# A change to a kernel

A Trainium2 kernel in raw Bass. Each change is traced through the code before it is run; then its result is given, and at the end why.

## The inputs

The reference program's inputs, by name, type and shape:

~~~text
x: float32 [32, 64, 256]
ctx_2048: float32 [32, 64, 256]
L0_xattn_Wh: float32 [2, 128, 128]
L0_xattn_wg_w: float32 [256, 256]
L0_xattn_wo_w: float32 [256, 256]
L0_xattn_gn_gamma: float32 [256]
L0_xattn_gn_beta: float32 [256]
L0_ffn_gate_w: float32 [16, 256]
L0_ffn_w_gate: float32 [16, 176, 256]
L0_ffn_w_up: float32 [16, 176, 256]
L0_ffn_w_down: float32 [16, 256, 176]
L1_ffn_gate_w: float32 [16, 256]
L1_ffn_expert_up_w: float32 [16, 352, 256]
L1_ffn_expert_down_w: float32 [16, 256, 176]
L1_ffn_shared_up_w: float32 [704, 256]
L1_ffn_shared_down_w: float32 [256, 352]
~~~

## The kernel

This version passes the check below. Parts that the changes do not touch are left out, as marked.

~~~python
from contextlib import ExitStack
import numpy as np
import concourse.bass as bass
from concourse import mybir
F32 = mybir.dt.float32
F32R = mybir.dt.float32r
BF16 = mybir.dt.bfloat16
ALU = mybir.AluOpType
ACT = mybir.ActivationFunctionType
AX = mybir.AxisListType.X
P = 128
B, S, D = 32, 64, 256
TOK = B * S
NT = TOK // P
DK = D // P
BLK = 512
NBLK = TOK // BLK
TPB = BLK // P
E = 16
# ... lines 20 to 23 left out
ROWS = 16
HALF = P // ROWS
# ... lines 26 to 28 left out
HEADS, HD = 16, 16
RH = 2
PAIRS = HEADS // 2
VW = 2 * (HD + 1)
WCOLS = 3 * DK * P
LN_EPS, GN_EPS = 1e-5, 1e-3
# ... lines 35 to 40 stand in the diff
                             cbig_d, floor_d, out_d):
    w_d = (w0_d, w1_d)
    with ExitStack() as ctx:
        def sb(name, shape, dt=F32):
            return ctx.enter_context(nc.sbuf_tensor(name, shape, dt))
        def sem(name):
            return ctx.enter_context(nc.semaphore(name))
        x = sb("x", [P, NT, D])
        ident = sb("ident", [P, P])
        identb = sb("identb", [P, P], BF16)
        mean_var = sb("mean_var", [P, 4, NT, 2])
        var_eps = sb("var_eps", [P, 4, NT])
# ... lines 53 to 59 stand in the diff
        xT = big[:, 0:DK * TOK].rearrange("p (k n) -> p k n", k=DK)
        qT = big[:, DK * TOK:2 * DK * TOK].rearrange("p (k n) -> p k n", k=DK)
        keys = big[:, :].rearrange("p (g a n) -> p g a n", g=DK, a=2)
        ctxT = sb("ctxT", [P, DK, TOK])
        ctxV = sb("ctxV", [P, B, PAIRS, HD])
        val_buf = sb("val_buf", [P, B * PAIRS * VW])
        kT = val_buf[:, 0:DK * TOK].rearrange("p (k n) -> p k n", k=DK)
# ... lines 67 to 70 left out
        vt, gate, gate_g, gate_b, yn, wy, wyT = (pair_of(2 * D * n, D) for n in range(7))
        sg, sgc, h = (pair_of(2 * BLK * n, BLK) for n in range(3))
        ysb = pair_of(6 * BLK, BLK)
# ... lines 74 to 78 left out
        wh = until_values(RH * P).rearrange("p (h n) -> p h n", h=RH)
        wg = until_values(DK * D).rearrange("p (k n) -> p k n", k=DK)
# ... lines 81 to 83 left out
        dmask = until_values(RH * S)[0:S]
        dup = until_values(P)[0:S]
        decayed = until_values(RH * S)[0:S]
        attn = until_values(RH * S)[0:S]
        attn_diag = until_values(RH * P).rearrange("p (h n) -> p h n", h=RH)
        gn_stats = sb("gn_stats", [P, 2, 6])
        gn_mv = sb("gn_mv", [P, 2, 2])
        gn_ve = sb("gn_ve", [P, 2])
        gn_rstd = sb("gn_rstd", [P, 2])
        parity = sb("parity", [P, 2])
# ... lines 94 to 98 left out
        q_t = sb("q_t", [P, 2, DK, P])
        router = sb("router", [P, 2 * DK * E])
        router_hi = sb("router_hi", [P, 2 * DK * E], F32R)
        router_lo = sb("router_lo", [P, 2 * DK * E], F32R)
        z = sb("z", [P, TPB, E])
        ez = sb("ez", [P, TPB, E])
        zmax = sb("zmax", [P, TPB])
# ... lines 106 to 114 left out
        cwp = sb("cwp", [P, TPB, P], BF16)
        cwT = sb("cwT", [P, BLK], BF16)
        weights = sb("weights", [P, 2, E // HALF, BLK])
        one = sb("one", [P, BLK])
        w_raw = sb("w_raw", [P, RAW, WCOLS])
        sel = sb("sel", [P, E // HALF, P], BF16)
        w_hi = sb("w_hi", [P, 2, WCOLS], F32R)
        w_lo = sb("w_lo", [P, 2, WCOLS], F32R)
        h_hi = sb("h_hi", [P, 2, BLK], F32R)
        h_lo = sb("h_lo", [P, 2, BLK], F32R)
        psum = ctx.enter_context(nc.psum_tensor("psum", [P, 8, 512], F32))
# ... lines 126 to 138 stand in the diff
            proj_done, x_added = (sem(n) for n in (
                "v_done", "v_evac", "g_done", "g_relu", "gates_ready", "o_done", "gn_var", "gn_ready", "wy_ready",
                "wyT_done", "wyT_evac", "proj_done", "x_added"))
        router_split, logits_done, z_ready, ez_ready, cwp_ready, cwT_done, cwT_evac, weights_done, weights_ready = (
            sem(n) for n in ("router_split", "logits_done", "z_ready", "ez_ready", "cwp_ready", "cwT_done", "cwT_evac",
                             "weights_done", "weights_ready"))
        w_in = [sem(f"w_in{j}") for j in range(RAW)]
        up_hi, down_hi, up_split, down_split, gate_done, up_done, down_done = (
            sem(n) for n in ("up_hi", "down_hi", "up_split", "down_split", "gate_done", "up_done", "down_done"))
        silu_ready, sgc_ready, h_ready, h_hi_ready, h_lo_ready, y_evac, yT_done, y_added = (
            sem(n) for n in ("silu_ready", "sgc_ready", "h_ready", "h_hi_ready", "h_lo_ready", "y_evac",
                             "yT_done", "y_added"))
# ... lines 151 to 154 left out
        dve_chain, pool_chain, out_done = sem("dve_chain"), sem("pool_chain"), sem("out_done")
# ... lines 156 to 169 left out
        def piece_of(k):
            n = B // (PIECES * NBLK)
# ... lines 172 to 179 stand in the diff
        block = ctx.enter_context(nc.Block())
        @block.sync
        def _(sp):
            sp.dma_start(ident[:], identf_d).then_inc(ident_in, 16)
            for j in range(NBLK):
                sp.dma_start(x[:, TPB * j:TPB * (j + 1), :],
                             x_d[BLK * j:BLK * (j + 1), :].rearrange("(t p) d -> p t d", p=P)).then_inc(x_in[j], 16)
# ... lines 187 to 211 left out
        def _(pool):
            count = [0]
            def chain(ins):
                count[0] += 1
                ins.then_inc(pool_chain, 1)
# ... lines 217 to 225 stand in the diff
                pool.memset(cand[:, :, E + k:E + k + 1], 2.0 + k).then_inc(memset_done, 1)
            for k in range(8 - TOPG):
                pool.memset(gcand[:, :, GROUPS + k:GROUPS + k + 1], 2.0 + k).then_inc(memset_done, 1)
            pool.memset(cwp[:], 0.0).then_inc(memset_done, 1)
            pool.memset(one[:], 1.0).then_inc(memset_done, 1)
            for j in range(NBLK):
                norm_scale(0, j)
# ... lines 233 to 238 stand in the diff
                pool.tensor_tensor(gate_b[:, p], gate[:, p], beta, ALU.mult).then_inc(gates_ready, 1)
                pool.wait_ge(gn_var, t + 1)
                chain(pool.tensor_scalar(gn_ve[:, p:p + 1], gn_mv[:, p, 1:2], GN_EPS, None, ALU.add))
                pool.tensor_tensor(gn_rstd[:, p:p + 1], gn_ve[:, p:p + 1], minus_half[:, 0:1],
                                   ALU.pow).then_inc(gn_ready, 1)
            def split_up(n, s):
                q, r, up = s % 2, s % RAW, slice(0, 2 * DK * P)
# ... lines 246 to 253 left out
            def values_piece(b, k):
                a, piece = k % 2, PIECES * b + k // 2
                rows, at, seqs = slice(S * a, S * (a + 1)), a * (HD + 1), piece_of(piece)
                pool.wait_ge(vals_clear, piece + 1)
                pool.wait_ge(vals_in, 16)
                pool.tensor_copy(vals[rows, seqs, :, at:at + HD], ctxV[rows, seqs]).then_inc(vals_ready, 1)
# ... lines 260 to 273 stand in the diff
                            values_piece(b, m - 8)
                    over_steps(pool, layer, first, step)
                if layer == 0:
                    norm_scale(2, 0)
# ... lines 278 to 312 stand in the diff
            def router_exp(ln, j):
                act.wait_ge(z_ready, NBLK * (ln // 2) + j + 1)
                act.activation(ez[:], z[:], ACT.Exp).then_inc(ez_ready, 1)
# ... lines 316 to 334 stand in the diff
                    at_least(act, yT_done, NBLK * layer + b)
                    act.copy(ysb, psum[:, 6:8, :]).then_inc(y_evac, 1)
                for b, first in blocks(layer):
                    def step(n, m, s):
# ... lines 339 to 345 left out
                        act.activation(sg[:, q], bank[q], ACT.Silu).then_inc(silu_ready, 1)
                        at_least(act, down_done, n - 1)
# ... lines 348 to 383 stand in the diff
                    j = i - 2
                    act.wait_ge(pT_done, j + 1)
                    at_least(act, pv_done, j - 1)
                    act.copy(probsT[:, j % 2, 0:BLK], bank[2]).then_inc(pT_act, 1)
                if 1 <= i <= NT:
                    act.wait_ge(shifted, i)
# ... lines 390 to 396 stand in the diff
            count = [0]
            def chain(ins):
                count[0] += 1
                ins.then_inc(dve_chain, 1)
                dve.wait_ge(dve_chain, count[0])
            def norm_stats(ln, j):
                for t in range(TPB * j, TPB * (j + 1)):
                    last = dve.bn_stats(stats[:, t, :], x[:, t, :])
# ... lines 405 to 462 stand in the diff
            def low(ln, t):
# ... lines 464 to 476 stand in the diff
                dve.wait_ge(ez_ready, NBLK * layer + j + 1)
                chain(dve.tensor_reduce(zsum[:], ez[:], AX, ALU.add))
# ... lines 479 to 512 left out
            def router_parts(ln, j):
# ... lines 514 to 516 left out
                chain(dve.tensor_tensor(z[:], cw[:], parts[0], ALU.subtract))
# ... lines 518 to 523 stand in the diff
                for a in range(2):
                    rows, at = slice(S * a, S * (a + 1)), a * (HD + 1) + HD
                    last = dve.memset(vals[rows, seqs, :, at:at + 1], 1.0)
                last.then_inc(vals_clear, 1)
            def mixture(layer):
                def weight_of(b, m):
                    if not isinstance(m, int):
                        return weights[:, b % 2, 1]
                    return weights[:, b % 2, m // HALF_SLABS] if m < EXPERT_SLABS else one[:]
# ... lines 533 to 539 stand in the diff
                        if isinstance(m, int) and m == 1 and b > 0:
                            add_sum(b - 1)
                        dve.wait_ge(silu_ready, n + 1)
                        if isinstance(m, int) and m == 0:
                            dve.wait_ge(weights_ready, NBLK * layer + b + 1)
                        dve.tensor_tensor(sgc[:, q], sg[:, q], weight_of(b, m), ALU.mult).then_inc(sgc_ready, 1)
                        dve.wait_ge(up_done, n + 1)
                        dve.wait_ge(sgc_ready, n + 1)
                        dve.tensor_tensor(h[:, q], sgc[:, q], bank[2 + q], ALU.mult).then_inc(h_ready, 1)
                        dve.wait_ge(h_hi_ready, n + 1)
# ... lines 550 to 595 stand in the diff
                if i >= 2:
# ... lines 597 to 599 left out
                    dve.tensor_copy(probsT[:, j % 2, BLK:2 * BLK], bank[3]).then_inc(pT_dve, 1)
                if i < NT:
# ... lines 602 to 615 left out
                    dve.tensor_reduce(smax[:, i % 2], heads(i), AX, ALU.max).then_inc(smax_ready, 1)
                if i >= 2:
# ... lines 618 to 620 left out
                    chain(dve.reciprocal(orec[:, j % 2], o[:, :, HD]))
# ... lines 622 to 652 stand in the diff
                pe.matmul(bank[2 + n % 2], wh[:, hd, :], xT[:, hd, cols], start=True, stop=True).then_inc(q_done, 1)
                at_least(pe, k_evac, n - 1)
                pe.matmul(bank[4 + n % 2], wh[:, hd, :], ctxT[:, hd, cols], start=True, stop=True).then_inc(k_done, 1)
            pe.wait_ge(q_evac, RH * NBLK)
            pe.wait_ge(k_evac, RH * NBLK)
# ... lines 658 to 662 left out
            last.then_inc(ret_scores, 1)
            pe.wait_ge(ret_attn, 1)
            pe.matmul(bank[7][:, 0:RH * S], dup, attn, start=True, stop=True).then_inc(ret_dup, 1)
            for i in range(NT + 4):
                if 1 <= i <= NT:
# ... lines 668 to 687 stand in the diff
                    p = (i - 3) % 2
                    pe.wait_ge(wy_ready, i - 2)
# ... lines 690 to 692 left out
                    last.then_inc(wyT_done, 1)
                if 4 <= i:
                    p = (i - 4) % 2
                    pe.wait_ge(wyT_evac, i - 3)
                    at_least(pe, x_added, i - 5)
                    for k in range(DK):
# ... lines 699 to 738 stand in the diff
                        q, r = s % 2, s % RAW
# ... lines 740 to 752 left out
                    def down(n, s, start, stop):
# ... lines 754 to 759 left out
                                         start, stop)
# ... lines 761 to 777 stand in the diff
                            down(n - 1, s - 1, isinstance(m, int) and m == 1, False)
                        elif b > 0:
                            down(n - 1, s - 1, False, True)
# ... lines 781 to 794 stand in the diff
                                  skip_group_check=True)
                    for b in range(2):
                        for g in range(DK):
                            for j in range(4):
                                rows, q = slice(32 * j, 32 * (j + 1)), slice(S * b, S * (b + 1))
                                seq = slice(S * (2 * i + b), S * (2 * i + b + 1))
                                last = pe.matmul(bank[4 + j][q, 2 * S * g:2 * S * (g + 1)], q_t[rows, p, g, q],
# ... lines 802 to 807 stand in the diff
                    j = i - 2
                    p = j % 2
                    pe.wait_ge(vals_ready, 2 * PIECES * NBLK)
# ... lines 811 to 816 stand in the diff
                            last = pe.matmul(bank[1][S * b:S * (b + 1), VW * n:VW * (n + 1)], probsT[:, p, q],
                                             vals[:, 2 * j + b, n, :], start=True, stop=True)
                    last.then_inc(pv_done, 1)
                if 1 <= i <= NT:
# ... lines 821 to 825 left out
                    for n in range(PAIRS):
# ... lines 827 to 833 stand in the diff
    gam = (1.0 - f(2.0) ** (-5.0 - np.arange(RH, dtype=f))).astype(f)
    at = np.arange(S, dtype=f)
# ... lines 836 to 838 left out
    dmask = np.ascontiguousarray(decay.transpose(2, 0, 1).reshape(S, RH * S), f)
# ... lines 840 to 842 left out
    sel = np.zeros((P, E // HALF, P), f)
# ... lines 844 to 898 left out
~~~

## The check

Each version is built for the chip and then run in the instruction-level simulator with its race detector on. The run must end, and the outputs must be finite and agree with the reference within bounds. A version can fail by a data race, a semaphore race, a deadlock, NaN or inf, wrong values, a read of memory that it has not written, or a refusal by the build. The simulator fills memory that was never written with NaN and refuses most reads of bytes that still belong to an earlier tile.

## Change 1, to the kernel above

~~~diff
--- before.py
+++ after.py
@@ -35,6 +35,8 @@
 MASKED = -10000.0
 RAW, UNROLL = 4, 4
 PREP_STEPS = 13
+STATS_FROM = 9
+PREP_FROM = (8, 7)
 PIECES = 2
 def retention_mixture_layers(nc, x_d, ctxT_d, ctxV_d, wh_d, wg_d, wo_d, gamma_d, beta_d, router_d,
                              w0_d, w1_d, sel_d, identf_d, identb_d, dmask_d, dup_d, par_d,
@@ -53,7 +55,7 @@
         rstd = sb("rstd", [P, 4, NT])
         minus_half = sb("minus_half", [P, NT])
         stats = sb("stats", [P, NT, 6])
-        xn = sb("xn", [P, 2, D])
+        xn = sb("xn", [P, 2, 2, D])
         x_hi = sb("x_hi", [P, 2, DK, BLK], F32R)
         x_lo = sb("x_lo", [P, 2, DK, BLK], F32R)
         big = sb("big", [P, 4 * TOK])
@@ -126,13 +128,26 @@
         bank = [psum[:, i, :] for i in range(8)]
         prep_bank = bank[5]
         def tr_bank(ln, t):
-            return (bank[t % 2], prep_bank, bank[0], prep_bank)[ln][:, 0:D]
-        logits_at = prep_bank[:, D:D + TPB * E].rearrange("p (t e) -> p t e", t=TPB)
-        cwT_at = prep_bank.bitcast(BF16)[:, 0:BLK]
+            if ln == 0:
+                return bank[t % 2][:, 0:D]
+            if ln == 2:
+                return bank[0][:, 0:D]
+            return bank[0][:, D:2 * D] if (ln, t // TPB) == (3, 0) else prep_bank[:, 0:D]
+        def sum_bank(b):
+            return psum[:, 6:8, :] if b + 1 < NBLK else psum[:, 2:4, :]
+        def logits_at(ln, j):
+            at = bank[1] if (ln, j) == (3, 0) else prep_bank
+            return at[:, PAIRS * VW:PAIRS * VW + TPB * E].rearrange("p (t e) -> p t e", t=TPB)
+        def cwT_at(ln, j):
+            if (ln, j) == (3, 0):
+                return bank[0].bitcast(BF16)[:, BLK:2 * BLK]
+            return prep_bank.bitcast(BF16)[:, 0:BLK]
         x_in = [sem(f"x_in{j}") for j in range(NBLK)]
         ident_in, consts_in, ctx_in, attw_in, vals_in = (sem(n) for n in ("ident_in", "consts_in", "ctx_in", "attw_in", "vals_in"))
-        memset_done, var_ready, rstd_ready, xn_ready, tr_done, tr_hi, tr_evac = (
-            sem(n) for n in ("memset_done", "var_ready", "rstd_ready", "xn_ready", "tr_done", "tr_hi", "tr_evac"))
+        var_ready, rstd_ready, xn_ready, tr_done, tr_evac = (
+            [sem(f"{n}{ln}") for ln in range(4)]
+            for n in ("var_ready", "rstd_ready", "xn_ready", "tr_done", "tr_evac"))
+        memset_done, tr_hi = sem("memset_done"), sem("tr_hi")
         q_done, k_done, q_evac, k_evac, ret_scores, ret_attn, ret_dup, ret_diag = (
             sem(n) for n in ("q_done", "k_done", "q_evac", "k_evac", "ret_scores", "ret_attn", "ret_dup", "ret_diag"))
         v_done, v_evac, g_done, g_relu, gates_ready, o_done, gn_var, gn_ready, wy_ready, wyT_done, wyT_evac, \
@@ -172,8 +187,6 @@
             return slice(n * k, n * (k + 1))
         def preparation(layer, b, m):
             return (2 * layer + 1, b + 1) if isinstance(m, int) and m < PREP_STEPS and b + 1 < NBLK else None
-        def statistics_step(m):
-            return isinstance(m, int) and m == PREP_STEPS - 1
         def at_least(eng, semaphore, value):
             if not isinstance(value, int) or value > 0:
                 eng.wait_ge(semaphore, value)
@@ -217,9 +230,9 @@
                 pool.wait_ge(pool_chain, count[0])
             def norm_scale(ln, j):
                 t = slice(TPB * j, TPB * (j + 1))
-                pool.wait_ge(var_ready, NBLK * ln + j + 1)
+                pool.wait_ge(var_ready[ln], j + 1)
                 chain(pool.tensor_scalar(var_eps[:, ln, t], mean_var[:, ln, t, 1], LN_EPS, None, ALU.add))
-                pool.tensor_tensor(rstd[:, ln, t], var_eps[:, ln, t], minus_half[:, t], ALU.pow).then_inc(rstd_ready, 1)
+                pool.tensor_tensor(rstd[:, ln, t], var_eps[:, ln, t], minus_half[:, t], ALU.pow).then_inc(rstd_ready[ln], 1)
             chain(pool.memset(minus_half[:], -0.5))
             pool.memset(attn_diag, 0.0).then_inc(memset_done, 1)
             for k in range(8 - TOPK[1]):
@@ -233,6 +246,8 @@
             pool.wait_ge(attw_in, 16 * 7)
             for t in range(NT):
                 p = t % 2
+                if t in (PREP_FROM[0], PREP_FROM[0] + TPB):
+                    norm_scale(1, (t - PREP_FROM[0]) // TPB)
                 pool.wait_ge(g_relu, t + 1)
                 at_least(pool, wy_ready, t - 1)
                 pool.tensor_tensor(gate_g[:, p], gate[:, p], gamma, ALU.mult)
@@ -260,14 +275,12 @@
                 pool.wait_ge(vals_ready, 2 * PIECES * b + k + 1)
             split_up(0, 0)
             for layer in range(2):
-                for j in range(2):
-                    norm_scale(2 * layer + 1, j)
                 for b, first in blocks(layer):
                     def step(n, m, s):
                         if not (isinstance(n, int) and n == STEPS - 1):
                             split_up(n + 1, s + 1)
                         split_down(n, s)
-                        if statistics_step(m) and b + 2 < NBLK:
+                        if isinstance(m, int) and m == STATS_FROM + TPB - 1 and b + 2 < NBLK:
                             norm_scale(2 * layer + 1, b + 2)
                         if layer == 0 and isinstance(m, int) and 8 <= m < 8 + 2 * PIECES:
                             pool.wait_ge(down_split, n + 1)
@@ -278,35 +291,16 @@
                     for t in range(NT):
                         if t % TPB == 0 and t // TPB + 1 < NBLK:
                             norm_scale(2, t // TPB + 1)
+                        if t in (PREP_FROM[1], PREP_FROM[1] + TPB):
+                            norm_scale(3, (t - PREP_FROM[1]) // TPB)
                         pool.wait_ge(smax_ready, t + 1)
                         sc = probs[:, t % 2].rearrange("p (h k) -> p h k", h=HEADS)
                         mx = smax[:, t % 2].unsqueeze(2).broadcast_to([P, HEADS, S])
                         pool.tensor_tensor(sc, sc, mx, ALU.subtract).then_inc(shifted, 1)
         @block.scalar
         def _(act):
-            for t in range(NT):
-                act.wait_ge(tr_done, t + 1)
-                act.copy(xT[:, :, P * t:P * (t + 1)],
-                         tr_bank(0, t).rearrange("p (k n) -> p k n", k=DK)).then_inc(tr_evac, 1)
-            for n in range(RH * NBLK):
-                hd, j = n // NBLK, n % NBLK
-                act.wait_ge(q_done, n + 1)
-                act.copy(qT[:, hd, BLK * j:BLK * (j + 1)], bank[2 + n % 2]).then_inc(q_evac, 1)
-            for i in range(NT + 3):
-                if i < NT:
-                    act.wait_ge(v_done, i + 1)
-                    at_least(act, o_done, i - 1)
-                    act.copy(vt[:, i % 2], bank[i % 2][:, 0:D]).then_inc(v_evac, 1)
-                    act.wait_ge(g_done, i + 1)
-                    at_least(act, gates_ready, i - 1)
-                    act.activation(gate[:, i % 2], bank[2 + i % 2][:, 0:D], ACT.Relu).then_inc(g_relu, 1)
-                if i >= 3:
-                    j = i - 3
-                    act.wait_ge(wyT_done, j + 1)
-                    at_least(act, proj_done, j - 1)
-                    act.copy(wyT[:, j % 2], bank[4][:, 0:D]).then_inc(wyT_evac, 1)
             def high(ln, t):
-                act.wait_ge(tr_done, NT * ln + t + 1)
+                act.wait_ge(tr_done[ln], t + 1)
                 cols = slice(P * (t % TPB), P * (t % TPB + 1))
                 act.copy(x_hi[:, t // TPB % 2, :, cols],
                          tr_bank(ln, t).rearrange("p (k n) -> p k n", k=DK)).then_inc(tr_hi, 1)
@@ -316,19 +310,56 @@
             def combine_weights(ln, j):
                 act.wait_ge(cwT_done, NBLK * (ln // 2) + j + 1)
                 at_least(act, weights_done, NBLK * (ln // 2) + j)
-                act.copy(cwT[:], cwT_at).then_inc(cwT_evac, 1)
+                act.copy(cwT[:], cwT_at(ln, j)).then_inc(cwT_evac, 1)
             def spread_weights(ln, j):
                 act.wait_ge(weights_done, NBLK * (ln // 2) + j + 1)
                 act.copy(weights[:, j % 2], psum[:, 4:6, :]).then_inc(weights_ready, 1)
-            def keys_piece(b, k):
-                g, a, cols = k // 2, k % 2, slice(BLK * b, BLK * (b + 1))
-                act.activation(keys[:, g, a, cols], ctxT[:, g, cols], ACT.Copy,
-                               scale=parity[:, a:a + 1]).then_inc(keys_ready, 1)
+            def prepare(ln, j, m):
+                if 1 <= m < 1 + TPB:
+                    high(ln, TPB * j + m - 1)
+                if m == 5:
+                    router_exp(ln, j)
+                if m == 11:
+                    combine_weights(ln, j)
+                if m == 12:
+                    spread_weights(ln, j)
+            def prepare_rest(ln):
+                for m in range(11, PREP_STEPS):
+                    prepare(ln, 0, m)
             def up_high(n, s):
                 q, r, up = s % 2, s % RAW, slice(0, 2 * DK * P)
                 act.wait_ge(w_in[r], (n - r) * (16 // RAW) + 16)
                 at_least(act, up_done, n - 1)
                 act.copy(w_hi[:, q, up], w_raw[:, r, up]).then_inc(up_hi, 1)
+            for t in range(NT):
+                act.wait_ge(tr_done[0], t + 1)
+                act.copy(xT[:, :, P * t:P * (t + 1)],
+                         tr_bank(0, t).rearrange("p (k n) -> p k n", k=DK)).then_inc(tr_evac[0], 1)
+            for n in range(RH * NBLK):
+                hd, j = n // NBLK, n % NBLK
+                act.wait_ge(q_done, n + 1)
+                act.copy(qT[:, hd, BLK * j:BLK * (j + 1)], bank[2 + n % 2]).then_inc(q_evac, 1)
+            for i in range(NT + 3):
+                if i < NT:
+                    act.wait_ge(v_done, i + 1)
+                    at_least(act, o_done, i - 1)
+                    act.copy(vt[:, i % 2], bank[3][:, 0:D]).then_inc(v_evac, 1)
+                    act.wait_ge(g_done, i + 1)
+                    at_least(act, gates_ready, i - 1)
+                    act.activation(gate[:, i % 2], bank[2][:, 0:D], ACT.Relu).then_inc(g_relu, 1)
+                if i >= 3:
+                    j = i - 3
+                    act.wait_ge(wyT_done, j + 1)
+                    at_least(act, proj_done, j - 1)
+                    act.copy(wyT[:, j % 2], bank[4][:, 0:D]).then_inc(wyT_evac, 1)
+                if PREP_FROM[0] < i:
+                    prepare(1, 0, i - PREP_FROM[0] - 1)
+                if i == NT // 2:
+                    up_high(0, 0)
+            def keys_piece(b, k):
+                g, a, cols = k // 2, k % 2, slice(BLK * b, BLK * (b + 1))
+                act.activation(keys[:, g, a, cols], ctxT[:, g, cols], ACT.Copy,
+                               scale=parity[:, a:a + 1]).then_inc(keys_ready, 1)
             def mixture(layer):
                 def sum_to_sbuf(b, through):
                     act.wait_ge(down_done, through)
@@ -348,36 +379,19 @@
                         act.copy(w_hi[:, q, down], w_raw[:, r, down]).then_inc(down_hi, 1)
                         act.wait_ge(h_ready, n + 1)
                         act.copy(h_hi[:, q], h[:, q]).then_inc(h_hi_ready, 1)
-                        prep = preparation(layer, b, m)
-                        if prep:
-                            ln, j = prep
-                            if 1 <= m < 1 + TPB:
-                                high(ln, TPB * j + m - 1)
-                            if m == 5:
-                                router_exp(ln, j)
-                            if m == 11:
-                                combine_weights(ln, j)
-                            if m == 12:
-                                spread_weights(ln, j)
+                        if preparation(layer, b, m):
+                            prepare(*preparation(layer, b, m), m)
                         if layer == 0 and isinstance(m, int) and 7 <= m < 11:
                             keys_piece(b, m - 7)
                     over_steps(act, layer, first, step)
                 sum_to_sbuf(NBLK - 1, first + NM[layer])
-            def first_block(layer):
-                ln = 2 * layer + 1
-                for t in range(TPB):
-                    high(ln, t)
-                router_exp(ln, 0)
-                combine_weights(ln, 0)
-                spread_weights(ln, 0)
-            up_high(0, 0)
-            first_block(0)
+            prepare_rest(1)
             mixture(0)
             act.wait_ge(yT_done, NBLK)
             def queries(t):
-                act.wait_ge(tr_done, 2 * NT + t + 1)
+                act.wait_ge(tr_done[2], t + 1)
                 at_least(act, s_done, t - 1)
-                act.copy(q_t[:, t % 2], tr_bank(2, t).rearrange("p (k n) -> p k n", k=DK)).then_inc(tr_evac, 1)
+                act.copy(q_t[:, t % 2], tr_bank(2, t).rearrange("p (k n) -> p k n", k=DK)).then_inc(tr_evac[2], 1)
             queries(0)
             for i in range(NT + 2):
                 if i >= 2:
@@ -390,7 +404,9 @@
                     act.activation(probs[:, (i - 1) % 2], probs[:, (i - 1) % 2], ACT.Exp).then_inc(probs_ready, 1)
                 if i + 1 < NT:
                     queries(i + 1)
-            first_block(1)
+                if PREP_FROM[1] <= i:
+                    prepare(3, 0, i - PREP_FROM[1])
+            prepare_rest(3)
             mixture(1)
         @block.vector
         def _(dve):
@@ -405,58 +421,18 @@
                 chain(last)
                 for t in range(TPB * j, TPB * (j + 1)):
                     last = dve.bn_aggr(mean_var[:, ln, t, :], stats[:, t, :])
-                last.then_inc(var_ready, 1)
+                last.then_inc(var_ready[ln], 1)
+            def tile_stats(ln, t):
+                chain(dve.bn_stats(stats[:, t, :], x[:, t, :]))
+                last = dve.bn_aggr(mean_var[:, ln, t, :], stats[:, t, :])
+                if t % TPB == TPB - 1:
+                    last.then_inc(var_ready[ln], 1)
             def normalise(ln, t):
                 if t % TPB == 0:
-                    dve.wait_ge(rstd_ready, NBLK * ln + t // TPB + 1)
-                at_least(dve, tr_done, NT * ln + t - 1)
-                dve.tensor_scalar(xn[:, t % 2], x[:, t, :], mean_var[:, ln, t, 0:1], rstd[:, ln, t:t + 1],
-                                  ALU.subtract, ALU.mult).then_inc(xn_ready, 1)
-            for j in range(NBLK):
-                dve.wait_ge(x_in[j], 16)
-                norm_stats(0, j)
-                if j > 0:
-                    for t in range(TPB * (j - 1), TPB * j):
-                        normalise(0, t)
-            for t in range(NT - TPB, NT):
-                normalise(0, t)
-            for n in range(RH * NBLK):
-                hd, j = n // NBLK, n % NBLK
-                dve.wait_ge(k_done, n + 1)
-                dve.tensor_copy(kT[:, hd, BLK * j:BLK * (j + 1)], bank[4 + n % 2]).then_inc(k_evac, 1)
-            dve.wait_ge(ret_scores, 1)
-            dve.wait_ge(attw_in, 16 * 7)
-            chain(dve.tensor_tensor(decayed, bank[6][0:S, 0:RH * S], dmask, ALU.mult))
-            chain(dve.scalar_tensor_tensor(out=attn, in0=decayed, scalar=-1.0, in1=decayed, op0=ALU.mult, op1=ALU.max))
-            dve.tensor_scalar(attn, attn, 1.0, None, ALU.max).then_inc(ret_attn, 1)
-            dve.wait_ge(ret_dup, 1)
-            dve.wait_ge(memset_done, 1)
-            for a in range(2):
-                rows = slice(S * a, S * (a + 1))
-                last = dve.tensor_copy(attn_diag[rows, :, rows],
-                                       bank[7][rows, 0:RH * S].rearrange("p (h s) -> p h s", h=RH))
-            last.then_inc(ret_diag, 1)
-            for i in range(NT + 3):
-                if 1 <= i <= NT:
-                    j = i - 1
-                    p = j % 2
-                    dve.wait_ge(gn_ready, j + 1)
-                    chain(dve.tensor_scalar(yn[:, p], bank[p][:, D:2 * D], gn_mv[:, p, 0:1], gn_rstd[:, p:p + 1],
-                                            ALU.subtract, ALU.mult))
-                    dve.wait_ge(gates_ready, j + 1)
-                    at_least(dve, wyT_done, j - 1)
-                    chain(dve.tensor_tensor(wy[:, p], yn[:, p], gate_g[:, p], ALU.mult))
-                    dve.tensor_tensor(wy[:, p], wy[:, p], gate_b[:, p], ALU.add).then_inc(wy_ready, 1)
-                if i < NT:
-                    p = i % 2
-                    dve.wait_ge(o_done, i + 1)
-                    chain(dve.bn_stats(gn_stats[:, p, :], bank[p][:, D:2 * D]))
-                    at_least(dve, gn_ready, i - 1)
-                    dve.bn_aggr(gn_mv[:, p, :], gn_stats[:, p, :]).then_inc(gn_var, 1)
-                if i >= 3:
-                    j = i - 3
-                    dve.wait_ge(proj_done, j + 1)
-                    dve.tensor_tensor(x[:, j, :], x[:, j, :], bank[6 + j % 2][:, 0:D], ALU.add).then_inc(x_added, 1)
+                    dve.wait_ge(rstd_ready[ln], t // TPB + 1)
+                at_least(dve, tr_done[ln], t - 1)
+                dve.tensor_scalar(xn[:, ln % 2, t % 2], x[:, t, :], mean_var[:, ln, t, 0:1], rstd[:, ln, t:t + 1],
+                                  ALU.subtract, ALU.mult).then_inc(xn_ready[ln], 1)
             def split_routers():
                 chain(dve.tensor_copy(router_hi[:], router[:]))
                 dve.tensor_tensor(router_lo[:], router[:], router_hi[:], ALU.subtract).then_inc(router_split, 1)
@@ -464,13 +440,13 @@
                 dve.wait_ge(tr_hi, NT * (ln // 2) + t + 1)
                 part, cols = t // TPB % 2, slice(P * (t % TPB), P * (t % TPB + 1))
                 dve.tensor_tensor(x_lo[:, part, :, cols], tr_bank(ln, t).rearrange("p (k n) -> p k n", k=DK),
-                                  x_hi[:, part, :, cols].bitcast(F32), ALU.subtract).then_inc(tr_evac, 1)
+                                  x_hi[:, part, :, cols].bitcast(F32), ALU.subtract).then_inc(tr_evac[ln], 1)
             def over(a, n=E):
                 return a.unsqueeze(2).broadcast_to([P, TPB, n])
             def router_shift(ln, j):
                 dve.wait_ge(logits_done, NBLK * (ln // 2) + j + 1)
-                chain(dve.tensor_reduce(zmax[:], logits_at, AX, ALU.max))
-                dve.tensor_tensor(z[:], logits_at, over(zmax[:]), ALU.subtract).then_inc(z_ready, 1)
+                chain(dve.tensor_reduce(zmax[:], logits_at(ln, j), AX, ALU.max))
+                dve.tensor_tensor(z[:], logits_at(ln, j), over(zmax[:]), ALU.subtract).then_inc(z_ready, 1)
             scores = cand[:, :, 0:E]
             def router_softmax(ln, j):
                 layer = ln // 2
@@ -518,6 +494,68 @@
                 chain(dve.tensor_copy(parts[1], z[:]))
                 dve.tensor_tensor(parts[2], z[:], parts[1], ALU.subtract).then_inc(cwp_ready, 1)
             router_stages = (router_softmax, router_groups, router_choose, router_norm, router_parts)
+            def prepare(ln, j, m):
+                if 1 <= m < 1 + TPB:
+                    low(ln, TPB * j + m - 1)
+                if m < TPB:
+                    normalise(ln, TPB * j + m)
+                if m == 5:
+                    router_shift(ln, j)
+                for at, stage in enumerate(router_stages):
+                    if m == 6 + at:
+                        stage(ln, j)
+            for j in range(NBLK):
+                dve.wait_ge(x_in[j], 16)
+                norm_stats(0, j)
+                if j > 0:
+                    for t in range(TPB * (j - 1), TPB * j):
+                        normalise(0, t)
+            for t in range(NT - TPB, NT):
+                normalise(0, t)
+            for n in range(RH * NBLK):
+                hd, j = n // NBLK, n % NBLK
+                dve.wait_ge(k_done, n + 1)
+                dve.tensor_copy(kT[:, hd, BLK * j:BLK * (j + 1)], bank[4 + n % 2]).then_inc(k_evac, 1)
+            dve.wait_ge(consts_in, 16 * 6)
+            split_routers()
+            dve.wait_ge(memset_done, 13)
+            dve.wait_ge(ret_scores, 1)
+            dve.wait_ge(attw_in, 16 * 7)
+            chain(dve.tensor_tensor(decayed, bank[6][0:S, 0:RH * S], dmask, ALU.mult))
+            chain(dve.scalar_tensor_tensor(out=attn, in0=decayed, scalar=-1.0, in1=decayed, op0=ALU.mult, op1=ALU.max))
+            dve.tensor_scalar(attn, attn, 1.0, None, ALU.max).then_inc(ret_attn, 1)
+            dve.wait_ge(ret_dup, 1)
+            for a in range(2):
+                rows = slice(S * a, S * (a + 1))
+                last = dve.tensor_copy(attn_diag[rows, :, rows],
+                                       bank[7][rows, 0:RH * S].rearrange("p (h s) -> p h s", h=RH))
+            last.then_inc(ret_diag, 1)
+            for i in range(NT + 3):
+                if 1 <= i <= NT:
+                    j = i - 1
+                    p = j % 2
+                    dve.wait_ge(gn_ready, j + 1)
+                    chain(dve.tensor_scalar(yn[:, p], bank[p][:, 0:D], gn_mv[:, p, 0:1], gn_rstd[:, p:p + 1],
+                                            ALU.subtract, ALU.mult))
+                    dve.wait_ge(gates_ready, j + 1)
+                    at_least(dve, wyT_done, j - 1)
+                    chain(dve.tensor_tensor(wy[:, p], yn[:, p], gate_g[:, p], ALU.mult))
+                    dve.tensor_tensor(wy[:, p], wy[:, p], gate_b[:, p], ALU.add).then_inc(wy_ready, 1)
+                if i < NT:
+                    p = i % 2
+                    dve.wait_ge(o_done, i + 1)
+                    chain(dve.bn_stats(gn_stats[:, p, :], bank[p][:, 0:D]))
+                    at_least(dve, gn_ready, i - 1)
+                    dve.bn_aggr(gn_mv[:, p, :], gn_stats[:, p, :]).then_inc(gn_var, 1)
+                if i >= 3:
+                    j = i - 3
+                    dve.wait_ge(proj_done, j + 1)
+                    dve.tensor_tensor(x[:, j, :], x[:, j, :], bank[6 + j % 2][:, 0:D], ALU.add).then_inc(x_added, 1)
+                if PREP_FROM[0] - TPB <= i < PREP_FROM[0] + TPB:
+                    dve.wait_ge(x_added, i - 3)
+                    tile_stats(1, i - (PREP_FROM[0] - TPB))
+                if PREP_FROM[0] <= i:
+                    prepare(1, 0, i - PREP_FROM[0])
             def clear_values(piece):
                 seqs = piece_of(piece)
                 chain(dve.memset(vals[:, seqs], 0.0))
@@ -533,7 +571,7 @@
                 def add_sum(b):
                     dve.wait_ge(yT_done, NBLK * layer + b + 1)
                     xs = x[:, TPB * b:TPB * (b + 1), :].rearrange("p (k t) d -> p k (t d)", k=2)
-                    dve.tensor_tensor(xs, xs, psum[:, 6:8, :], ALU.add).then_inc(y_added, 1)
+                    dve.tensor_tensor(xs, xs, sum_bank(b), ALU.add).then_inc(y_added, 1)
                 for b, first in blocks(layer):
                     def step(n, m, s):
                         q = s % 2
@@ -550,46 +588,20 @@
                         at_least(dve, down_done, n - 1)
                         dve.tensor_tensor(h_lo[:, q], h[:, q], h_hi[:, q].bitcast(F32), ALU.subtract) \
                            .then_inc(h_lo_ready, 1)
-                        prep = preparation(layer, b, m)
-                        if prep:
-                            ln, j = prep
-                            if 1 <= m < 1 + TPB:
-                                low(ln, TPB * j + m - 1)
-                            if m < TPB:
-                                normalise(ln, TPB * j + m)
-                            if m == 5:
-                                router_shift(ln, j)
-                            for at, stage in enumerate(router_stages):
-                                if m == 6 + at:
-                                    stage(ln, j)
-                        if statistics_step(m) and b + 2 < NBLK:
-                            norm_stats(2 * layer + 1, b + 2)
+                        if preparation(layer, b, m):
+                            prepare(*preparation(layer, b, m), m)
+                        if isinstance(m, int) and 0 <= m - STATS_FROM < TPB and b + 2 < NBLK:
+                            tile_stats(2 * layer + 1, TPB * (b + 2) + m - STATS_FROM)
                         if layer == 0 and isinstance(m, int) and 6 <= m < 6 + PIECES:
                             clear_values(PIECES * b + m - 6)
                     over_steps(dve, layer, first, step)
+                if layer == 0:
+                    norm_stats(2, 0)
+                    for t in range(2):
+                        normalise(2, t)
                 add_sum(NBLK - 1)
                 dve.wait_ge(y_added, NBLK * (layer + 1))
-            def first_block(layer):
-                ln = 2 * layer + 1
-                norm_stats(ln, 0)
-                for t in range(TPB):
-                    normalise(ln, t)
-                    if t >= 1:
-                        low(ln, t - 1)
-                low(ln, TPB - 1)
-                norm_stats(ln, 1)
-                router_shift(ln, 0)
-                for stage in router_stages:
-                    stage(ln, 0)
-            dve.wait_ge(consts_in, 16 * 6)
-            split_routers()
-            dve.wait_ge(x_added, NT)
-            dve.wait_ge(memset_done, 13)
-            first_block(0)
             mixture(0)
-            norm_stats(2, 0)
-            for t in range(2):
-                normalise(2, t)
             def heads(t):
                 return probs[:, t % 2].rearrange("p (h k) -> p h k", h=HEADS)
             for i in range(NT + 2):
@@ -622,31 +634,66 @@
                     chain(dve.tensor_tensor(onorm[:, j % 2].rearrange("p (h d) -> p h d", d=HD), o[:, :, 0:HD],
                                             orec[:, j % 2].unsqueeze(2).broadcast_to([P, HEADS, HD]), ALU.mult))
                     dve.tensor_tensor(x[:, j, :], x[:, j, :], onorm[:, j % 2], ALU.add).then_inc(att_added, 1)
+                if PREP_FROM[1] - TPB <= i < PREP_FROM[1] + TPB:
+                    dve.wait_ge(att_added, i - 2)
+                    tile_stats(3, i - (PREP_FROM[1] - TPB))
+                if PREP_FROM[1] <= i:
+                    prepare(3, 0, i - PREP_FROM[1])
             dve.wait_ge(att_added, NT)
-            first_block(1)
             mixture(1)
         @block.tensor
         def _(pe):
             def transposes(ln, t):
-                g = NT * ln + t
-                pe.wait_ge(xn_ready, g + 1)
+                pe.wait_ge(xn_ready[ln], t + 1)
                 if ln % 2 == 1 and t % TPB == 0:
                     at_least(pe, weights_ready, NBLK * (ln // 2) + t // TPB)
-                at_least(pe, tr_evac, g if ln else g - 1)
+                at_least(pe, tr_evac[ln], t if ln else t - 1)
                 for k in range(DK):
                     last = pe.transpose(tr_bank(ln, t)[:, P * k:P * (k + 1)],
-                                        xn[:, t % 2, P * k:P * (k + 1)], ident[:])
-                last.then_inc(tr_done, 1)
+                                        xn[:, ln % 2, t % 2, P * k:P * (k + 1)], ident[:])
+                last.then_inc(tr_done[ln], 1)
             def three(out, a, b, start, stop):
                 pe.matmul(out, a[0], b[0], start=start, stop=False)
                 pe.matmul(out, a[0], b[1], start=False, stop=False)
                 return pe.matmul(out, a[1], b[0], start=False, stop=stop)
+            def logits(ln, t):
+                layer, j, i = ln // 2, t // TPB, t % TPB
+                pe.wait_ge(tr_evac[ln], t + 1)
+                tile = slice(P * i, P * (i + 1))
+                for k in range(DK):
+                    e = slice((layer * DK + k) * E, (layer * DK + k + 1) * E)
+                    last = three(logits_at(ln, j)[:, i, :], (x_hi[:, j % 2, k, tile], x_lo[:, j % 2, k, tile]),
+                                 (router_hi[:, e], router_lo[:, e]), k == 0, k == DK - 1)
+                if i == TPB - 1:
+                    last.then_inc(logits_done, 1)
+            def combine_weights(ln, j):
+                pe.wait_ge(cwp_ready, NBLK * (ln // 2) + j + 1)
+                for t in range(TPB):
+                    last = pe.transpose(cwT_at(ln, j)[:, P * t:P * (t + 1)], cwp[:, t, :], identb[:])
+                last.then_inc(cwT_done, 1)
+            def spread_weights(ln, j):
+                pe.wait_ge(cwT_evac, NBLK * (ln // 2) + j + 1)
+                for g in range(E // HALF):
+                    last = pe.matmul(bank[4 + g], sel[:, g, :], cwT[:], start=True, stop=True)
+                last.then_inc(weights_done, 1)
+            def prepare(ln, j, m):
+                if 2 <= m < 2 + TPB:
+                    logits(ln, TPB * j + m - 2)
+                if 1 <= m < 1 + TPB:
+                    transposes(ln, TPB * j + m - 1)
+                if m == 11:
+                    combine_weights(ln, j)
+                if m == 12:
+                    spread_weights(ln, j)
+            def prepare_rest(ln, begin):
+                for m in range(begin, PREP_STEPS):
+                    prepare(ln, 0, m)
             pe.wait_ge(ident_in, 16)
             for t in range(NT):
                 transposes(0, t)
             pe.wait_ge(attw_in, 16 * 7)
             pe.wait_ge(ctx_in, 16)
-            pe.wait_ge(tr_evac, NT)
+            pe.wait_ge(tr_evac[0], NT)
             for n in range(RH * NBLK):
                 hd, cols = n // NBLK, slice(BLK * (n % NBLK), BLK * (n % NBLK + 1))
                 at_least(pe, q_evac, n - 1)
@@ -668,20 +715,20 @@
                     p = (i - 1) % 2
                     pe.wait_ge(v_evac, i)
                     pe.wait_ge(ret_diag, 1)
+                    at_least(pe, wy_ready, i - 2)
                     for hd in range(RH):
-                        last = pe.matmul(bank[p][:, D + P * hd:D + P * (hd + 1)], attn_diag[:, hd, :],
+                        last = pe.matmul(bank[p][:, P * hd:P * (hd + 1)], attn_diag[:, hd, :],
                                          vt[:, p, P * hd:P * (hd + 1)], start=True, stop=True)
                     last.then_inc(o_done, 1)
                 if i < NT:
                     p, tile = i % 2, slice(P * i, P * (i + 1))
-                    at_least(pe, wy_ready, i - 1)
                     for hd in range(RH):
-                        last = pe.matmul(bank[p][:, P * hd:P * (hd + 1)], ctxT[:, hd, tile], wh[:, hd, :],
+                        last = pe.matmul(bank[3][:, P * hd:P * (hd + 1)], ctxT[:, hd, tile], wh[:, hd, :],
                                          start=True, stop=True)
                     last.then_inc(v_done, 1)
-                    at_least(pe, g_relu, i - 1)
+                    at_least(pe, g_relu, i)
                     for k in range(DK):
-                        last = pe.matmul(bank[2 + p][:, 0:D], xT[:, k, tile], wg[:, k, :], start=k == 0,
+                        last = pe.matmul(bank[2][:, 0:D], xT[:, k, tile], wg[:, k, :], start=k == 0,
                                          stop=k == DK - 1)
                     last.then_inc(g_done, 1)
                 if 3 <= i < NT + 3:
@@ -699,40 +746,15 @@
                         last = pe.matmul(bank[6 + p][:, 0:D], wyT[:, p, P * k:P * (k + 1)], wo[:, k, :],
                                          start=k == 0, stop=k == DK - 1)
                     last.then_inc(proj_done, 1)
-            def logits(ln, t):
-                layer, j, i = ln // 2, t // TPB, t % TPB
-                pe.wait_ge(tr_evac, NT * ln + t + 1)
-                tile = slice(P * i, P * (i + 1))
-                for k in range(DK):
-                    e = slice((layer * DK + k) * E, (layer * DK + k + 1) * E)
-                    last = three(logits_at[:, i, :], (x_hi[:, j % 2, k, tile], x_lo[:, j % 2, k, tile]),
-                                 (router_hi[:, e], router_lo[:, e]), k == 0, k == DK - 1)
-                if i == TPB - 1:
-                    last.then_inc(logits_done, 1)
-            def combine_weights(ln, j):
-                pe.wait_ge(cwp_ready, NBLK * (ln // 2) + j + 1)
-                for t in range(TPB):
-                    last = pe.transpose(cwT_at[:, P * t:P * (t + 1)], cwp[:, t, :], identb[:])
-                last.then_inc(cwT_done, 1)
-            def spread_weights(ln, j):
-                pe.wait_ge(cwT_evac, NBLK * (ln // 2) + j + 1)
-                for g in range(E // HALF):
-                    last = pe.matmul(bank[4 + g], sel[:, g, :], cwT[:], start=True, stop=True)
-                last.then_inc(weights_done, 1)
-            def first_block(layer):
-                ln = 2 * layer + 1
-                for t in range(TPB):
-                    transposes(ln, t)
-                    logits(ln, t)
-                combine_weights(ln, 0)
-                spread_weights(ln, 0)
+                if PREP_FROM[0] < i:
+                    prepare(1, 0, i - PREP_FROM[0] - 1)
             def mixture(layer):
                 def sum_transposed(b):
                     pe.wait_ge(y_evac, NBLK * layer + b + 1)
                     for t in range(TPB):
                         for k in range(DK):
                             at = D * (t % 2) + P * k
-                            last = pe.transpose(bank[6 + t // 2][:, at:at + P], ysb[:, k, P * t:P * (t + 1)], ident[:])
+                            last = pe.transpose(sum_bank(b)[:, t // 2, at:at + P], ysb[:, k, P * t:P * (t + 1)], ident[:])
                     last.then_inc(yT_done, 1)
                 for b, first in blocks(layer):
                     def up(n, m, s):
@@ -761,17 +783,8 @@
                         last.then_inc(down_done, 1)
                     def step(n, m, s):
                         up(n, m, s)
-                        prep = preparation(layer, b, m)
-                        if prep:
-                            ln, j = prep
-                            if 2 <= m < 2 + TPB:
-                                logits(ln, TPB * j + m - 2)
-                            if 1 <= m < 1 + TPB:
-                                transposes(ln, TPB * j + m - 1)
-                            if m == 11:
-                                combine_weights(ln, j)
-                            if m == 12:
-                                spread_weights(ln, j)
+                        if preparation(layer, b, m):
+                            prepare(*preparation(layer, b, m), m)
                         if isinstance(m, int) and m == 1:
                             at_least(pe, y_added, NBLK * layer + b)
                         if not isinstance(m, int) or m > 0:
@@ -781,14 +794,14 @@
                     over_steps(pe, layer, first, step)
                 down(first + NM[layer] - 1, first + NM[layer] - 1, False, True)
                 sum_transposed(NBLK - 1)
-            first_block(0)
+            prepare_rest(1, PREP_STEPS - 2)
             mixture(0)
             transposes(2, 0)
             for i in range(NT + 2):
                 if i < NT:
                     p = i % 2
                     pe.wait_ge(keys_ready, 4 * NBLK)
-                    pe.wait_ge(tr_evac, 2 * NT + i + 1)
+                    pe.wait_ge(tr_evac[2], i + 1)
                     at_least(pe, s_evac, i)
                     for j in range(4):
                         pe.matmul(bank[4 + j][:, 0:4 * S], identb[:], cbig[:], start=True, stop=False,
@@ -802,6 +815,7 @@
                                                  keys[rows, g, :, seq], start=False, stop=True,
                                                  skip_group_check=True)
                     last.then_inc(s_done, 1)
+                at_least(pe, tr_evac[3], min(i - PREP_FROM[1] - 1, TPB))
                 if i + 1 < NT:
                     transposes(2, i + 1)
                 if i >= 2:
@@ -811,6 +825,8 @@
                     pe.wait_ge(pT_act, j + 1)
                     pe.wait_ge(pT_dve, j + 1)
                     at_least(pe, att_added, j)
+                    if i > PREP_FROM[1] + 5:
+                        pe.wait_ge(z_ready, NBLK + 1)
                     for b in range(2):
                         for n in range(PAIRS):
                             q = slice(P * n + S * b, P * n + S * (b + 1))
@@ -827,7 +843,11 @@
                         last = pe.transpose(bank[2 + n // 4][:, P * (n % 4):P * (n % 4 + 1)],
                                             probs[:, p, P * n:P * (n + 1)], ident[:])
                     last.then_inc(pT_done, 1)
-            first_block(1)
+                if PREP_FROM[1] <= i:
+                    pe.wait_ge(tr_evac[2], min(i + 2, NT))
+                    pe.wait_ge(att_added, i - 1)
+                    prepare(3, 0, i - PREP_FROM[1])
+            prepare_rest(3, PREP_STEPS - 2)
             mixture(1)
 def masks():
     f = np.float32
~~~

### Trace

1. Hunks in order.
- Constants: `STATS_FROM = 9`, `PREP_FROM = (8, 7)`.
- `xn` gains a dimension, growing from 2 KiB to 4 KiB per partition.
- `tr_bank`, `logits_at`, `cwT_at` and the new `sum_bank` move PSUM places: ln 3 block 0 goes to banks 0 and 1, the last block sum to banks 2 and 3.
- Five semaphores become lists by `ln`.
- Pool: `norm_scale` calls for ln 1 and 3 move into the two tile loops.
- ACT: `prepare` and `prepare_rest`; `up_high(0, 0)` moves to i = 8; vt is read from bank 3, gate from bank 2.
- DVE: `tile_stats`, `prepare`; `first_block` goes, and with it the x_added wait for NT. `norm_stats(2, 0)` goes before the last `add_sum`.
- PE: the same preparation inside both loops, new waits on tr_evac, z_ready and att_added.

2. Coverage of m, with NT = 16 and TPB = 4. In retention, DVE runs i = 8..18, m = 0..10, which holds all five stages 6..10. ACT runs i = 9..18, m = 0..9, and `prepare_rest` gives 11 and 12; its m = 10 is empty. PE runs to i = 19, m = 0..10, then 11 and 12. In attention all three engines run i = 7..17, m = 0..10, then ACT and PE do 11 and 12. No stage is skipped or doubled.

3. Does retention deadlock, since DVE leads by one trip? DVE i = 9 runs `low(1,0)`, which needs `high` in ACT i = 10, which needs `transposes(1,0)` in PE i = 10. PE i = 10 needs wy_ready 8 (DVE i = 8), x_added 5 (DVE i = 7), v_evac 10 and g_relu 10 (ACT i = 9). ACT i = 10 needs gates_ready 9, Pool t = 8, which first does `norm_scale(1, 0)` on var_ready[1] 1, raised by DVE i = 7. At i = 13 `router_shift` needs `logits(1,3)` in PE i = 14, which asks wy_ready 12 (DVE i = 12) and tr_evac[1] 4 (DVE i = 12). Last, DVE i = 18 needs proj_done 16 from PE i = 19, which asks wyT_evac 16 (ACT i = 18) and x_added 14. Every demand points backwards.

4. Statistics inputs. `tile_stats(1, i - 4)` follows `dve.wait_ge(x_added, i - 3)`: at i = 4, tile 0 with count 1; at i = 11, tile 7 with count 8. Blocks 2 and 3 come from mixture steps m = 9..12 for b = 0, 1, and Pool scales at m = 12. In attention, `tile_stats(3, i - 3)` follows att_added i - 2, again tile plus one.

5. Is the removed `dve.wait_ge(x_added, NT)` missed? Tiles 8..15 are read in the mixture without a new x_added wait. The Trainium skill warns that same-engine read-after-write needs a semaphore. It also calls VectorE strict FIFO, and `router_parts` at i = 18 runs `chain(...)` after the add of tile 15. The wait on that later instruction comes after the add's completion. `norm_stats` also chains only its last `bn_stats`, so this form of ordering is used there too. The cwp_ready increment likewise follows the reads of banks 6 and 7 before PE's next `down`.

6. Retention banks. `v` writes bank 3 after `pe.wait_ge(v_evac, i)`; `g` writes bank 2 after g_relu i, so single buffers suffice. `o` of tile i - 1 enters bank (i-1)%2 after wy_ready i - 2, which covers tile i - 3, the last reader of that bank. Bank 5 holds transposes in columns 0..255 and logits in 272..335; PE waits tr_evac[1] before each rewrite. `spread_weights` writes banks 4 and 5 after cwT_evac, with wyT already evacuated.

7. Attention, bank 0: can `transposes(2, i+1)` strike while ln 3 data is being read in columns 256..511? `transposes(3,t)` issues at i = 8 + t; at i = 9 + t PE asks `min(i - 7 - 1, 4)` = t + 1 of tr_evac[3] first. At i = 12 it asks 4. The other way, PE waits tr_evac[2] for i + 2, tile i + 1, before `prepare`. Both directions close.

8. Attention, bank 1: pv uses columns 0..271, logits 272..335. Logits run at i = 9..12 after att_added i - 1, so DVE has finished with pv of tile i - 2. DVE reads logits at i = 12; PE's pv at i = 13 asks z_ready 5 because 13 > 12. The pv start flag clears bits, not data, and the finished logits groups need no further accumulation.

9. Attention deadlock. At i = 8 PE's tail needs att_added 7, which DVE i = 8 raises before `prepare`, and tr_evac[2] 10, from ACT `queries(9)`, also before its `prepare`. Then `high(3,0)` and `low(3,0)` follow in that trip. `rstd_ready[3]` comes from Pool t = 7, whose var_ready[3] comes from DVE i = 6. At i = 12, z_ready follows PE's tail and precedes ACT's exp.

10. `sum_bank(3)` in banks 2 and 3: `sum_transposed(3)` follows the last `down` and y_evac, so the last `up` result was read for h. The sum is read by `add_sum` before DVE's first smax, on which probs_ready and the next PE write to banks 2 and 3 depend. Scores meanwhile enter banks 4..7, where y_evac has already cleared banks 6 and 7. `normalise(2, t)` before `add_sum(3)` reads only tiles 0 and 1, summed at b = 1, and Pool supplies rstd_ready[2] after its own steps.

11. Names and counters. `xn[:, ln % 2]` separates ln 2 from ln 3, which are now interleaved, and per-ln semaphores keep their counts apart. tr_hi, z_ready and cwp_ready still rise in block order. `consts_in` and memset_done 13 are moved earlier, and Pool's memsets precede its `norm_scale(0, j)`. `prepare_rest(3)` reuses bank 0 after all queries are evacuated.

12. Space: `xn` adds 2 KiB. Several buffers sit in omitted lines, so the total cannot be formed.

13. Weighing: no fault follows from the printed lines. The riskiest new access is the logits read in bank 1 beside pv, closed by `pe.wait_ge(z_ready, NBLK + 1)`; the next is bank 0, closed by the tr_evac waits. What remains open is the unseen space total and the hidden queue of loads. The forecast is a pass.

Verdict before the run: it passes the check (chance of passing: 77 in 100).

### Result

The version passed the check.

## Why change 1 passed

A near version failed with a data race:

~~~text
PsumBankConflict: PSUM bank conflict (core 0): PE WRITE(psum) and the earlier DVE READ(psum) both use PSUM bank 0, partitions 0-31, and nothing orders them: the earlier instruction is DVE instruction #64 and engine PE is only synchronized with DVE instructions through #63.
Prior Instruction I-4166 : DVE BNStats wait:S[o_done]>=1 out=[dt.float32@gn_stats_set:[[12, 128], [1, 6]]] in=[dt.float32@psum_set+256:[[4096, 128], [1, 256]]]  update:S[dve_chain]++1
[cut]
~~~

From that version to this one (the hunks that bear on the fault; 3 others are left out):

~~~diff
--- before.py
+++ after.py
@@ -344,8 +344,8 @@
                     act.wait_ge(v_done, i + 1)
                     at_least(act, o_done, i - 1)
-                    act.copy(vt[:, i % 2], bank[i % 2][:, 0:D]).then_inc(v_evac, 1)
+                    act.copy(vt[:, i % 2], bank[3][:, 0:D]).then_inc(v_evac, 1)
                     act.wait_ge(g_done, i + 1)
                     at_least(act, gates_ready, i - 1)
-                    act.activation(gate[:, i % 2], bank[2 + i % 2][:, 0:D], ACT.Relu).then_inc(g_relu, 1)
+                    act.activation(gate[:, i % 2], bank[2][:, 0:D], ACT.Relu).then_inc(g_relu, 1)
                 if i >= 3:
                     j = i - 3
@@ -536,5 +536,5 @@
                     p = j % 2
                     dve.wait_ge(gn_ready, j + 1)
-                    chain(dve.tensor_scalar(yn[:, p], bank[p][:, D:2 * D], gn_mv[:, p, 0:1], gn_rstd[:, p:p + 1],
+                    chain(dve.tensor_scalar(yn[:, p], bank[p][:, 0:D], gn_mv[:, p, 0:1], gn_rstd[:, p:p + 1],
                                             ALU.subtract, ALU.mult))
                     dve.wait_ge(gates_ready, j + 1)
@@ -545,5 +545,5 @@
                     p = i % 2
                     dve.wait_ge(o_done, i + 1)
-                    chain(dve.bn_stats(gn_stats[:, p, :], bank[p][:, D:2 * D]))
+                    chain(dve.bn_stats(gn_stats[:, p, :], bank[p][:, 0:D]))
                     at_least(dve, gn_ready, i - 1)
                     dve.bn_aggr(gn_mv[:, p, :], gn_stats[:, p, :]).then_inc(gn_var, 1)
@@ -718,5 +718,5 @@
                     at_least(pe, wy_ready, i - 2)
                     for hd in range(RH):
-                        last = pe.matmul(bank[p][:, D + P * hd:D + P * (hd + 1)], attn_diag[:, hd, :],
+                        last = pe.matmul(bank[p][:, P * hd:P * (hd + 1)], attn_diag[:, hd, :],
                                          vt[:, p, P * hd:P * (hd + 1)], start=True, stop=True)
                     last.then_inc(o_done, 1)
@@ -724,10 +724,10 @@
                     p, tile = i % 2, slice(P * i, P * (i + 1))
                     for hd in range(RH):
-                        last = pe.matmul(bank[p][:, P * hd:P * (hd + 1)], ctxT[:, hd, tile], wh[:, hd, :],
+                        last = pe.matmul(bank[3][:, P * hd:P * (hd + 1)], ctxT[:, hd, tile], wh[:, hd, :],
                                          start=True, stop=True)
                     last.then_inc(v_done, 1)
-                    at_least(pe, g_relu, i - 1)
+                    at_least(pe, g_relu, i)
                     for k in range(DK):
-                        last = pe.matmul(bank[2 + p][:, 0:D], xT[:, k, tile], wg[:, k, :], start=k == 0,
+                        last = pe.matmul(bank[2][:, 0:D], xT[:, k, tile], wg[:, k, :], start=k == 0,
                                          stop=k == DK - 1)
                     last.then_inc(g_done, 1)
~~~

The place where the near version broke was PSUM bank 0 in the retention loop; bank 1 is used there in the same way. This version puts v in `bank[3]` and o alone in `bank[p][:, P * hd:P * (hd + 1)]`. The first reuse of bank 0 is o of tile 2 at i = 3, and `at_least(pe, wy_ready, i - 2)` then asks 1. That count is raised after BNStats and the `yn` read of tile 0. Bank 3 is refilled only after `pe.wait_ge(v_evac, i)`, bank 2 after `at_least(pe, g_relu, i)`.

In the near version v went to columns 0..255 of `bank[p]` and o to columns 256..511. At i = 2 v of tile 2 enters bank 0, but the wait printed there asks wy_ready 0, which is no wait. The message names BNStats with `S[o_done]>=1` at `psum_set+256`, which is tile 0. The PE writer is not named; likely it is that v matmul. The original kernel had `at_least(pe, wy_ready, i - 1)` before v, which protected it.

The rule comes from the message and the Trainium skill's PSUM page: two engines conflict by bank and 32-partition quadrant, disjoint columns included.

The trace in hindsight. The forecast was right. Step 6 decided it: wy_ready i - 2 covers tile i - 3, the previous user of that bank. The recounts hold: m = 0..10 on i = 8..18, logits columns 272..335, wy_ready 8 at i = 10. Step 5 rests on an inference: the Trainium skill states strict FIFO for VectorE, not that the awaited `chain(...)` implies the earlier add has completed. The simulator accepted it; on a chip not run. Step 12 rested on left-out lines, and the result settles that the buffers fit. Step 13 ranked bank 1 beside pv as riskiest; the near run stopped earlier, in the retention loop, so it does not test that place.

To carry over. When a change weakens a wait that guarded a PSUM bank, list every matmul that writes that bank on the first reuse, disjoint columns included, and check that the new count covers the last reader of the earlier tile.
